# Prologue rework: layernorm and ReLU fused on the Scalar engine, first chunks double-buffered in W and E, column sum of h moved to TensorE

A Trainium2 kernel in raw Bass, reviewed for correctness before it was run.

## The reference

~~~python
import numpy as np
import jax
import jax.numpy as jnp
def _softmax(x, axis=-1):
    return jax.nn.softmax(x, axis=axis)
def _gelu(x):
    return jax.nn.gelu(x, approximate=True)
def _silu(x):
    return jax.nn.silu(x)
def _sigmoid(x):
    return jax.nn.sigmoid(x)
def _layernorm(x, axis=-1, eps=1e-5):
    m = jnp.mean(x, axis=axis, keepdims=True)
    v = jnp.var(x, axis=axis, keepdims=True)
    return (x - m) / jnp.sqrt(v + eps)
def _scatter_add(tgt, idx, src, axis=0):
    return tgt.at[idx].add(src)
def _segment_sum(src, seg, n):
    return jax.ops.segment_sum(src, seg, n)
kernel_name = 'mk_adj_preln_d1_adj_256_915fe2'
def setup_inputs(seed: int = 0):
    np.random.seed(seed)
    _w = jnp.asarray
    def _rec_inputs():
        import jax
        import jax.numpy as jnp
        _gk = jax.random.key(seed)
        x = -0.0005207 + 1.001 * jax.random.normal(jax.random.fold_in(_gk, 1), (8192, 256), jnp.float32)
        _w = (1.0 + jnp.arange(8192, dtype=jnp.float32)) ** -0.5
        _w = _w / _w.mean()
        _pij = jnp.clip(0.00195312 * _w[:, None] * _w[None, :], 0.0, 1.0)
        _a = jax.random.uniform(jax.random.fold_in(_gk, 2), (8192, 8192)) < _pij
        adj = _a.astype(jnp.int32)
        return x, adj
    x, adj = _rec_inputs()
    def _L0_gnn_setup():
        import jax, jax.numpy as jnp
        import numpy as np
        N, D = (8192, 256)
        NEG_BIG = -9000000000000000.0
        key = jax.random.key(seed)
        k1, k2, k3 = jax.random.split(key, 3)
        h = jax.random.normal(k1, (N, D), dtype=jnp.float32)
        adj = jax.random.randint(k2, (N, N), 0, 2, dtype=jnp.int32)
        bound = np.sqrt(6.0 / (2 * D + 1)).astype(np.float32)
        a = jax.random.uniform(k3, (2 * D, 1), dtype=jnp.float32, minval=-bound, maxval=bound)
        return {'h': h, 'adj': adj, 'a': a}
    _L0_gnn_all = _L0_gnn_setup()
    _L0_gnn_in = {k: v for k, v in _L0_gnn_all.items() if k in ('a', )}
    del _L0_gnn_all
    return {
        "x": x,
        "adj": adj,
        "L0_gnn_a": _L0_gnn_in["a"],
    }
def reference(x, adj, L0_gnn_a):
    import jax
    import jax.numpy as jnp
    def _L0_gnn_ref(h, adj, a):
        import jax, jax.numpy as jnp
        import numpy as np
        N, D = (8192, 256)
        NEG_BIG = -9000000000000000.0
        d = h.shape[1]
        h1 = h @ a[:d]
        h2 = h @ a[d:]
        e = jax.nn.leaky_relu(h1 + h2.T, negative_slope=0.01)
        attention = jnp.where(adj > 0, e, NEG_BIG)
        attention = jax.nn.softmax(attention, axis=1)
        return attention @ h
    h = jnp.maximum(_layernorm(x, axis=-1), 0.0)
    x = x + _L0_gnn_ref(h, adj, L0_gnn_a)
    return x
_drawn_inputs = setup_inputs
def setup_inputs(seed=0):
    import zlib
    import numpy as np
    out = dict(_drawn_inputs(seed))
    spreads = {}
    factors = {}
    for name, (base, spread) in spreads.items():
        noise = np.random.default_rng([zlib.crc32(name.encode()), seed]).standard_normal(out[name].shape)
        drawn = base * np.exp(spread * noise) if base else spread * noise
        out[name] = jnp.asarray(drawn.astype(out[name].dtype))
    for name, factor in factors.items():
        out[name] = (out[name] * factor).astype(out[name].dtype)
    return out
~~~

## The kernel before

This version passed the check below.

~~~python
import concourse.bass as bass
from concourse import mybir
from contextlib import ExitStack
def masked_graph_attention(nc, x, adj, a, out):
    f32, f32r, i32, i8 = mybir.dt.float32, mybir.dt.float32r, mybir.dt.int32, mybir.dt.int8
    f8 = mybir.dt.float8e5
    ALU = mybir.AluOpType
    ACT = mybir.ActivationFunctionType
    ds = bass.ds
    P = 128
    N, D = x.shape
    G = 4
    BLK = P * G
    NB = N // BLK
    NI = NB // 2
    NT = N // P
    CI, PI = 2, 4
    CB, PB = CI * NI, PI * NI
    NTOT = NB * NI
    PAIR = 2 * BLK
    WC = D + 2
    HL, LL = 4, 2
    PS = 320
    ENDING = {0: [0, 1], 1: [2], 2: [3], 3: []}
    EPS = 1e-5
    SLOPE = 0.01
    HEADROOM = 35.0
    x_v = x.rearrange("(c p e) d -> c p (e d)", p=P, e=G)
    out_v = out.rearrange("(c p e) d -> c p (e d)", p=P, e=G)
    adj_v = adj.rearrange("(b p t) j -> b p t j", p=P, t=G)
    a_row = a.rearrange("k o -> o k")
    ctx = ExitStack()
    with ctx:
        def sb(name, shape, dt):
            return ctx.enter_context(nc.sbuf_tensor(name, shape, dt))
        def pb(name, shape, dt):
            return ctx.enter_context(nc.psum_tensor(name, shape, dt))
        def sem(name):
            return ctx.enter_context(nc.semaphore(name))
        h_hi = sb("h_hi", [P, NT, WC], f32r)
        h_lo = sb("h_lo", [P, NT, WC], f32r)
        adj_in = sb("adj_in", [P, CI, G, BLK], i32)
        mask8 = sb("mask8", [P, CI, G, BLK], f8)
        mask_words = mask8[:, :, :, :].rearrange("p c t j -> p (c t j)").bitcast(f32).rearrange(
            "p (c t w) -> p c t w", c=CI, t=G)
        E = sb("E", [P, 2, PAIR], f32)
        W = sb("W", [P, 2, PAIR], f32)
        w_hi = sb("w_hi", [P, HL, PAIR], f32r)
        w_lo = sb("w_lo", [P, LL, PAIR], f32r)
        r_rep = sb("r_rep", [P, 2, BLK], f32)
        ident = sb("ident", [P, P], f32)
        ones = sb("ones", [P, P], f32)
        a_rep = r_rep[:, 1, 0:2 * D]
        xb = sb("xb", [P, G, D], f32)
        hb = sb("hb", [P, G, D], f32)
        hmean, hshare = hb[:, 0, :], hb[:, 1, :]
        rb_later = hb[:, 2:4, :].rearrange("p a (u i) -> p (a u) i", i=P)
        rb_first = W[:, 1, 0:BLK].rearrange("p (t i) -> p t i", t=G)
        stage = sb("stage", [P, G, WC], f32)
        hacc = stage[:, :, 0:D]
        r_all = sb("r_all", [P, NT], f32)
        q_all = sb("q_all", [P, NT], f32)
        bst = sb("bst", [P, G, 6], f32)
        mv = sb("mv", [P, G, 2], f32)
        rstd = sb("rstd", [P, G], f32)
        mhalf = sb("mhalf", [P, G], f32)
        h12 = sb("h12", [P, 2, G], f32)
        anorm = sb("anorm", [P, 2], f32)
        nshift = sb("nshift", [P, 2], f32)
        nsum = sb("nsum", [P, 1], f32)
        floor = sb("floor", [P, 1], f32)
        eps = sb("eps", [P, G], f32)
        d_now = sb("d_now", [P, G], f32)
        half = sb("half", [P, 2], f32)
        zrow = sb("zrow", [P, G], f32)
        den = sb("den", [P, G], f32)
        rinv = sb("rinv", [P, G], f32)
        acc = pb("acc", [P, G, 512], f32)
        T = pb("T", [P, CI, BLK], f32)
        T8 = T[:, :, :].rearrange("p c w -> p (c w)").bitcast(i8).rearrange("p (c i e) -> p c e i", c=CI, e=G)
        rep = pb("rep", [P, BLK], f32)
        hs_ps = pb("hs_ps", [P, 512], f32)
        junk = hs_ps[:, :].rearrange("p (u d) -> p u d", u=2)
        s_a = sem("a_loaded")
        s_adj = [sem(f"adj_loaded{i}") for i in range(CI)]
        s_x = sem("x_loaded")
        s_const = sem("constants_ready")
        s_pool = sem("pool_step")
        s_mask = sem("mask_ready")
        s_gate = sem("convert_gate")
        s_vgate = sem("aggregate_gate")
        s_T = sem("mask_transposed")
        s_e = sem("e_ready")
        s_w = sem("w_ready")
        s_hi = sem("hi_ready")
        s_lo = sem("lo_ready")
        s_lop = sem("lo_pool_ready")
        s_used = sem("pair_used")
        s_acc = sem("acc_done")
        s_free = sem("acc_evacuated")
        s_den = sem("den_step")
        s_rinv = sem("rinv_ready")
        s_fin = sem("finish_step")
        s_y = sem("rows_normalised")
        s_o = sem("out_ready")
        s_stored = sem("x_buffer_free")
        s_rb = sem("rb_ready")
        s_rep = sem("rep_ready")
        s_rr = sem("r_rep_ready")
        s_bn = sem("bn_done")
        s_st = sem("stats_ready")
        s_rs = sem("rstd_ready")
        s_z = sem("normed")
        s_h = sem("h_ready")
        s_dot = sem("row_sums_done")
        s_ex = sem("exps_ready")
        s_hacc = sem("hacc_done")
        s_g = sem("scaled_ready")
        s_hh = sem("h_hi_ready")
        s_hl = sem("h_lo_ready")
        s_ns = sem("nshift_ready")
        s_fl = sem("floor_ready")
        s_hp = sem("hsum_psum_ready")
        s_hs = sem("hsum_ready")
        block = ctx.enter_context(nc.Block())
        def run(eng, iteration):
            def one(b, first_block, last_block):
                iteration(b, 0, first_block, last_block, True, False)
                with eng.Fori(1, NI - 1) as it:
                    iteration(b, it, first_block, last_block, False, False)
                iteration(b, NI - 1, first_block, last_block, False, True)
            one(0, True, False)
            with eng.Fori(1, NB - 1) as b:
                one(b, False, False)
            one(NB - 1, False, True)
        @block.sync
        def _(sp):
            def load_x(c):
                sp.dma_start(xb[:, :, :].rearrange("p e d -> p (e d)"), x_v[c]).then_inc(s_x, 16)
            def load_adj(b, it, kc, wait):
                n = b * NI + it
                if wait:
                    sp.wait_ge(s_mask, n * CI + kc - 1)
                sp.dma_start(adj_in[:, kc, :, :], adj_v[b, :, :, ds((it * CI + kc) * BLK, BLK)]).then_inc(
                    s_adj[kc], 16)
            def iteration(b, it, first_block, last_block, first, last):
                for kc in range(CI):
                    if first_block:
                        c = it * CI + kc
                        if not (first and kc == 0):
                            sp.wait_ge(s_z, c)
                        load_x(c)
                        if first and kc == 0:
                            sp.dma_start(a_rep, a_row.partition_broadcast(P)).then_inc(s_a, 16)
                    load_adj(b, it, kc, not (first_block and first))
                if last and first_block:
                    sp.wait_ge(s_z, NB)
                    sp.sem_inc(s_stored, 16)
            run(sp, iteration)
            sp.wait_ge(s_stored, 16 * (NB + 1))
        @block.gpsimd
        def _(pool):
            nc.gpsimd.memset(ident[:], 0.0).then_inc(s_pool, 1)
            nc.gpsimd.memset(ones[:], 1.0)
            nc.gpsimd.memset(mhalf[:], -0.5)
            nc.gpsimd.memset(half[:], 0.5)
            nc.gpsimd.memset(eps[:], EPS)
            nc.gpsimd.memset(hacc, 0.0)
            nc.gpsimd.memset(h_hi[:, :, D + 1:WC].bitcast(f32), 0.0)
            nc.gpsimd.memset(h_lo[:, :, D + 1:WC].bitcast(f32), 0.0)
            pool.wait_ge(s_pool, 1)
            nc.gpsimd.affine_select(out=ident[:], in_=ident[:], compare_op=ALU.not_equal, fill=1.0, base=0,
                                    pattern=[[-1, P]], channel_multiplier=1).then_inc(s_const, 1)
            pool.wait_ge(s_const, 1)
            pool.wait_ge(s_dot, 2)
            nc.gpsimd.tensor_tensor(nshift[:], anorm[:], half[:], ALU.pow).then_inc(s_pool, 1)
            pool.wait_ge(s_pool, 2)
            nc.gpsimd.tensor_scalar(anorm[:], nshift[:], -(1.0 - SLOPE) * float(D) ** 0.5, HEADROOM,
                                    ALU.mult, ALU.add).then_inc(s_pool, 1)
            pool.wait_ge(s_pool, 3)
            nc.gpsimd.tensor_scalar(nshift[:], anorm[:], 0.0, None, ALU.min).then_inc(s_pool, 1)
            pool.wait_ge(s_pool, 4)
            nc.gpsimd.tensor_tensor(nsum[:], nshift[:, 0:1], nshift[:, 1:2], ALU.add).then_inc(s_ns, 1)
            def norm(c):
                pool.wait_ge(s_st, c + 1)
                if not isinstance(c, int) or c > 0:
                    pool.wait_ge(s_z, c)
                nc.gpsimd.tensor_tensor(rstd[:], mv[:, :, 1], eps[:], ALU.add).then_inc(s_pool, 1)
                pool.wait_ge(s_pool, 5 + c)
                nc.gpsimd.tensor_tensor(rstd[:], rstd[:], mhalf[:], ALU.pow).then_inc(s_rs, 1)
            def scale(c):
                pool.wait_ge(s_h, c + 1)
                nc.gpsimd.tensor_tensor(hacc, hacc, hb[:, :, :], ALU.add).then_inc(s_hacc, 1)
                pool.wait_ge(s_ex, c + 1)
                pool.wait_ge(s_hacc, c + 1)
                nc.gpsimd.tensor_tensor(hb[:, :, :], hb[:, :, :], d_now[:].unsqueeze(2).to_broadcast([P, G, D]),
                                        ALU.mult).then_inc(s_g, 1)
            def spread_r(b):
                if isinstance(b, int) and b == 0:
                    pool.wait_ge(s_ex, 1)
                else:
                    if isinstance(b, int) and b == 1:
                        pool.wait_ge(s_hl, NB)
                    pool.wait_ge(s_rep, b)
                pool.wait_ge(s_const, 1)
                rb = rb_first if isinstance(b, int) and b == 0 else rb_later
                nc.gpsimd.tensor_copy(rb, r_all[:, ds(G * b, G)].unsqueeze(2).to_broadcast([P, G, P])
                                      ).then_inc(s_rb, 1)
            def subtract(g, k, early):
                pool.wait_ge(s_hi, g + 1)
                if not early:
                    pool.wait_ge(s_used, g + 1 - LL)
                nc.gpsimd.tensor_tensor(w_lo[:, k % LL, PAIR - PS:PAIR], W[:, k % 2, PAIR - PS:PAIR],
                                        w_hi[:, k % HL, PAIR - PS:PAIR].bitcast(f32), ALU.subtract).then_inc(s_lop, 1)
            def finish(b, t):
                i = G * b + t
                if t == 0:
                    pool.wait_ge(s_x, 16 * (NB + b + 1))
                pool.wait_ge(s_y, i + 1)
                nc.gpsimd.tensor_tensor(xb[:, t, :], xb[:, t, :], stage[:, t, 0:D], ALU.add).then_inc(s_fin, 1)
                pool.wait_ge(s_fin, i + 1)
                nc.gpsimd.tensor_tensor(xb[:, t, :], xb[:, t, :], hshare, ALU.add).then_inc(s_o, 1)
            def iteration(b, it, first_block, last_block, first, last):
                n = b * NI + it
                if first and not last_block and first_block:
                    norm(0)
                    scale(0)
                    spread_r(0)
                    norm(1)
                    scale(1)
                if (last if first_block else first) and not last_block:
                    spread_r(b + 1)
                for k in range(PI):
                    if first_block and not last:
                        c = it * CI + k // 2 + 2
                        if k % 2 == 0:
                            norm(c)
                        else:
                            scale(c)
                    subtract(n * PI + k, k, first_block and first and k < LL)
                    if last and not first_block:
                        for t in ENDING[k]:
                            finish(b - 1, t)
            run(pool, iteration)
            for t in range(G):
                finish(NB - 1, t)
        @block.scalar
        def _(act):
            act.wait_ge(s_ns, 1)
            nc.scalar.activation(floor[:], nsum[:], ACT.Exp).then_inc(s_fl, 1)
            def relu(c):
                act.wait_ge(s_dot, 2 * G * (c + 1) + 2)
                hf = hb[:, :, :].rearrange("p e d -> p (e d)")
                nc.scalar.activation(hf, hf, ACT.Relu).then_inc(s_h, 1)
            def exps(c):
                k = ds(G * c, G)
                act.wait_ge(s_dot, 2 * G * (c + 1) + 2)
                nc.scalar.activation(r_all[:, k], h12[:, 0, :], ACT.Exp, bias=nshift[:, 0:1], scale=1.0 - SLOPE)
                nc.scalar.activation(q_all[:, k], h12[:, 1, :], ACT.Exp, bias=nshift[:, 1:2], scale=1.0 - SLOPE)
                nc.scalar.activation(d_now[:], h12[:, 1, :], ACT.Exp, scale=SLOPE).then_inc(s_ex, 1)
            def round_h(c):
                act.wait_ge(s_g, c + 1)
                act.wait_ge(s_ex, c + 1)
                nc.scalar.activation(h_hi[:, ds(G * c, G), 0:D], hb[:, :, :], ACT.Copy)
                nc.scalar.activation(h_hi[:, ds(G * c, G), D], d_now[:], ACT.Copy).then_inc(s_hh, 1)
            def convert(n, kc, wait):
                act.wait_ge(s_adj[kc], 16 * (n + 1))
                if wait:
                    act.wait_ge(s_T, n * CI + kc - 1)
                act.sem_inc(s_gate, 1)
                nc.scalar.activation(mask8[:, kc, :, :].rearrange("p t j -> p (t j)"),
                                     adj_in[:, kc, :, :].rearrange("p t j -> p (t j)"),
                                     ACT.Copy, bias=-0.5, scale=1.0, saturate=False).then_inc(s_mask, 1)
            def round_w(g, k, wait):
                act.wait_ge(s_w, g + 1)
                if wait:
                    act.wait_ge(s_used, g + 1 - HL)
                nc.scalar.activation(w_hi[:, k % HL, :], W[:, k % 2, :], ACT.Copy).then_inc(s_hi, 1)
            def copy_r(b):
                if isinstance(b, int) and b == 1:
                    act.wait_ge(s_dot, 2 * G * NB + 2)
                act.wait_ge(s_rep, b + 1)
                nc.scalar.activation(r_rep[:, b % 2, :], rep[:, :], ACT.Copy).then_inc(s_rr, 1)
            def evacuate(b):
                for t in range(G):
                    if t < G - 1:
                        act.wait_ge(s_acc, (G - 1) * b + t + 1)
                    else:
                        act.wait_ge(s_used, (b + 1) * PB)
                    if t == 0:
                        if isinstance(b, int) and b == 0:
                            act.wait_ge(s_hp, 1)
                        else:
                            act.wait_ge(s_o, G * b)
                    nc.scalar.activation(stage[:, t, :], acc[:, t, 0:WC], ACT.Copy).then_inc(s_free, 1)
            def normalise(b, t):
                i = G * b + t
                if t == 0:
                    act.wait_ge(s_rinv, b + 1)
                if not isinstance(b, int) or i > 0:
                    act.wait_ge(s_o, i)
                nc.scalar.activation(stage[:, t, 0:D], stage[:, t, 0:D], ACT.Copy, scale=rinv[:, t:t + 1])
                nc.scalar.activation(hshare, hmean, ACT.Copy, scale=zrow[:, t:t + 1]).then_inc(s_y, 1)
            def load_x_again(b):
                act.wait_ge(s_stored, 16 * (b + 1))
                act.dma_start(xb[:, :, :].rearrange("p e d -> p (e d)"), x_v[b]).then_inc(s_x, 16)
            def store(b):
                act.wait_ge(s_o, G * (b + 1))
                act.dma_start(out_v[b], xb[:, :, :].rearrange("p e d -> p (e d)")).then_inc(s_stored, 16)
            def iteration(b, it, first_block, last_block, first, last):
                n = b * NI + it
                if first_block and first:
                    for c in range(2):
                        exps(c)
                        relu(c)
                        if c == 0:
                            copy_r(0)
                        round_h(c)
                    convert(0, 0, False)
                for kc in range(CI):
                    if not (last_block and last and kc == 1):
                        convert(n + (kc + 1) // CI, (kc + 1) % CI, not (first_block and first and kc == 0))
                    for k in (2 * kc, 2 * kc + 1):
                        if last and first_block and k == 1:
                            copy_r(b + 1)
                            if first_block:
                                act.wait_ge(s_hp, 1)
                                nc.scalar.activation(hmean, hs_ps[:, 0:D], ACT.Copy, scale=1.0 / N
                                                     ).then_inc(s_hs, 1)
                        round_w(n * PI + k, k, not (first_block and first))
                        if last and not first_block:
                            for t in ENDING[k]:
                                normalise(b - 1, t)
                        if first_block and not last:
                            c = it * CI + kc + 2
                            if k % 2 == 0:
                                exps(c)
                                relu(c)
                            else:
                                round_h(c)
                        if first and not first_block and k == 1:
                            evacuate(b - 1)
                if last and not first_block:
                    store(b - 1)
                if first and not first_block:
                    load_x_again(b - 1)
                    if not last_block:
                        copy_r(b + 1)
            run(act, iteration)
            evacuate(NB - 1)
            load_x_again(NB - 1)
            for t in range(G):
                normalise(NB - 1, t)
            store(NB - 1)
        @block.vector
        def _(dve):
            def stats(c):
                dve.wait_ge(s_x, 16 * (c + 1))
                if not isinstance(c, int) or c > 0:
                    dve.wait_ge(s_rs, c)
                for e in range(G):
                    last = nc.vector.bn_stats(bst[:, e, :], xb[:, e, :])
                last.then_inc(s_bn, 1)
                dve.wait_ge(s_bn, c + 1)
                dve.sem_inc(s_vgate, 1)
                for e in range(G):
                    last = nc.vector.bn_aggr(mv[:, e, :], bst[:, e, :])
                last.then_inc(s_st, 1)
            def normalise(c):
                dve.wait_ge(s_rs, c + 1)
                dve.wait_ge(s_st, c + 1)
                if not isinstance(c, int) or c > 0:
                    dve.wait_ge(s_hh, c)
                    dve.wait_ge(s_hl, c)
                    dve.wait_ge(s_ex, c)
                for e in range(G):
                    last = nc.vector.tensor_scalar(hb[:, e, :], xb[:, e, :], mv[:, e, 0:1], rstd[:, e:e + 1],
                                                   ALU.subtract, ALU.mult)
                last.then_inc(s_z, 1)
                dve.wait_ge(s_z, c + 1)
                for e in range(G):
                    for j in range(2):
                        dve.wait_ge(s_dot, 2 * G * c + 2 * e + j + 1)
                        nc.vector.scalar_tensor_tensor(junk[:, j, :], hb[:, e, :], 0.0, a_rep[:, j * D:(j + 1) * D],
                                                       ALU.max, ALU.mult, accum_out=h12[:, j, e:e + 1]
                                                       ).then_inc(s_dot, 1)
            def rest_h(c):
                dve.wait_ge(s_hh, c + 1)
                nc.vector.tensor_tensor(h_lo[:, ds(G * c, G), D], d_now[:],
                                        h_hi[:, ds(G * c, G), D].bitcast(f32), ALU.subtract)
                nc.vector.tensor_tensor(h_lo[:, ds(G * c, G), 0:D], hb[:, :, :],
                                        h_hi[:, ds(G * c, G), 0:D].bitcast(f32), ALU.subtract).then_inc(s_hl, 1)
            def factors(b, c, g, k):
                if not isinstance(g, int) or g > 1:
                    dve.wait_ge(s_w, g - 1)
                for u in range(2):
                    e = 2 * (k % 2) + u
                    last = nc.vector.tensor_scalar(E[:, k % 2, u * BLK:(u + 1) * BLK], r_rep[:, b % 2, :],
                                                   q_all[:, ds(G * c + e, 1)], floor[:], ALU.mult, ALU.max)
                last.then_inc(s_e, 1)
            def weights(c_tot, g, k, wait):
                dve.wait_ge(s_T, c_tot + 1)
                dve.wait_ge(s_e, g + 1)
                if wait:
                    dve.wait_ge(s_lo, g - 1)
                    dve.wait_ge(s_lop, g - 1)
                kc = k // 2
                e0 = 2 * (k % 2)
                nc.vector.scalar_tensor_tensor(W[:, k % 2, :].rearrange("p (e i) -> p e i", e=2),
                                               T8[:, kc, e0:e0 + 2, :], 0.0,
                                               E[:, k % 2, :].rearrange("p (e i) -> p e i", e=2),
                                               ALU.is_gt, ALU.mult).then_inc(s_w, 1)
            def subtract(g, k, early):
                dve.wait_ge(s_hi, g + 1)
                if not early:
                    dve.wait_ge(s_used, g + 1 - LL)
                nc.vector.tensor_tensor(w_lo[:, k % LL, 0:PAIR - PS], W[:, k % 2, 0:PAIR - PS],
                                        w_hi[:, k % HL, 0:PAIR - PS].bitcast(f32), ALU.subtract).then_inc(s_lo, 1)
            def denominators(b):
                dve.wait_ge(s_free, G * (b + 1))
                if not isinstance(b, int) or b > 0:
                    dve.wait_ge(s_y, G * b)
                nc.vector.tensor_scalar(zrow[:], stage[:, :, D], 0.0, None, ALU.is_equal).then_inc(s_den, 1)
                dve.wait_ge(s_den, 2 * b + 1)
                nc.vector.tensor_tensor(den[:], zrow[:], stage[:, :, D], ALU.add).then_inc(s_den, 1)
                dve.wait_ge(s_den, 2 * b + 2)
                nc.vector.reciprocal(rinv[:], den[:]).then_inc(s_rinv, 1)
            dve.wait_ge(s_a, 16)
            for j in range(2):
                nc.vector.scalar_tensor_tensor(junk[:, j, :], a_rep[:, j * D:(j + 1) * D], 1.0,
                                               a_rep[:, j * D:(j + 1) * D], ALU.mult, ALU.mult,
                                               accum_out=anorm[:, j:j + 1]).then_inc(s_dot, 1)
            for c in range(2):
                stats(c)
                normalise(c)
                rest_h(c)
            dve.wait_ge(s_fl, 1)
            dve.wait_ge(s_rr, 1)
            factors(0, 0, 0, 0)
            def iteration(b, it, first_block, last_block, first, last):
                n = b * NI + it
                for k in range(PI):
                    kc = k // 2
                    g = n * PI + k
                    c = it * CI + kc
                    prologue = first_block and not last
                    if prologue and k % 2 == 0:
                        stats(c + 2)
                    if not (first_block and first and k < 2):
                        subtract(g - 2, (k + 2) % 4, first_block and first)
                    if k < PI - 1:
                        factors(b, it * CI + (k + 1) // 2, g + 1, k + 1)
                    elif not last:
                        factors(b, it * CI + CI, g + 1, 0)
                    elif not last_block:
                        dve.wait_ge(s_rr, b + 2)
                        factors(b + 1, 0, g + 1, 0)
                    weights(n * CI + kc, g, k, not (first_block and first and k < 2))
                    if prologue and k % 2 == 0:
                        normalise(c + 2)
                    if prologue and k % 2 == 1:
                        rest_h(c + 2)
                if first and not first_block:
                    denominators(b - 1)
            run(dve, iteration)
            for k in range(2, 4):
                subtract(NTOT * PI - 4 + k, k, False)
            denominators(NB - 1)
        @block.tensor
        def _(pe):
            pe.wait_ge(s_const, 1)
            def transpose_mask(n, kc, wait):
                g = n * CI + kc
                pe.wait_ge(s_mask, g + 1)
                if wait:
                    pe.wait_ge(s_w, 2 * (g - 1))
                for t in range(G):
                    last = nc.tensor.transpose(T[:, kc, t * P:(t + 1) * P], mask_words[:, kc, t, :], ident[:])
                last.then_inc(s_T, 1)
            def lay_out_r(b):
                pe.wait_ge(s_rb, b + 1)
                if not isinstance(b, int) or b > 0:
                    pe.wait_ge(s_rr, b)
                rb = rb_first if isinstance(b, int) and b == 0 else rb_later
                for t in range(G):
                    last = nc.tensor.transpose(rep[:, t * P:(t + 1) * P], rb[:, t, :], ident[:])
                last.then_inc(s_rep, 1)
            def products(b, c, g, k, start, stop, fresh):
                pe.wait_ge(s_hi, g + 1)
                pe.wait_ge(s_lo, g + 1)
                pe.wait_ge(s_lop, g + 1)
                for t in range(G):
                    if start and not fresh:
                        pe.wait_ge(s_free, G * (b - 1) + t + 1)
                    for u in range(2):
                        tile = G * c + 2 * (k % 2) + u
                        cols = slice(u * BLK + t * P, u * BLK + (t + 1) * P)
                        rhs_hi = h_hi[:, ds(tile, 1), :].rearrange("p o w -> p (o w)")
                        rhs_lo = h_lo[:, ds(tile, 1), :].rearrange("p o w -> p (o w)")
                        nc.tensor.matmul(acc[:, t, 0:WC], w_hi[:, k % HL, cols], rhs_hi,
                                         start=start and u == 0, stop=False)
                        nc.tensor.matmul(acc[:, t, 0:WC], w_hi[:, k % HL, cols], rhs_lo, start=False, stop=False)
                        last = nc.tensor.matmul(acc[:, t, 0:WC], w_lo[:, k % LL, cols], rhs_hi,
                                                start=False, stop=stop and u == 1)
                    if stop and t < G - 1:
                        last.then_inc(s_acc, 1)
                last.then_inc(s_used, 1)
            def iteration(b, it, first_block, last_block, first, last):
                n = b * NI + it
                if first_block and first:
                    lay_out_r(0)
                    transpose_mask(0, 0, False)
                    transpose_mask(0, 1, False)
                if last and first_block:
                    lay_out_r(b + 1)
                    if first_block:
                        pe.wait_ge(s_hacc, NB)
                        for e in range(G):
                            mm = nc.tensor.matmul(hs_ps[:, 0:D], ones[:], stage[:, e, 0:D],
                                                  start=(e == 0), stop=(e == G - 1))
                        mm.then_inc(s_hp, 1)
                for k in range(PI):
                    kc = k // 2
                    c = it * CI + kc
                    if first_block:
                        pe.wait_ge(s_hl, c + 1)
                    products(b, c, n * PI + k, k, first and k == 0, last and k == PI - 1, first_block)
                    if k % 2 == 0 and not (last_block and last):
                        transpose_mask(n + 1, kc, True)
                    if k == 1 and first and not first_block and not last_block:
                        lay_out_r(b + 1)
            run(pe, iteration)
_INS = ['x', 'adj', 'L0_gnn_a']
def kernel(**inputs):
    import numpy as _np
    import concourse.bacc as _bacc
    from concourse import mybir as _mybir
    from concourse.bass_utils import run_bass_kernel_spmd as _run
    nc = _bacc.Bacc("TRN2", target_bir_lowering=False, num_devices=1)
    arrays, args = {}, []
    for name in _INS:
        v = _np.ascontiguousarray(inputs[name])
        arrays[f"in_{name}_dram"] = v
        args.append(nc.dram_tensor(f"in_{name}_dram", v.shape, _mybir.dt.from_np(v.dtype), kind="ExternalInput").ap())
    shape = inputs["x"].shape
    args.append(nc.dram_tensor("out_dram", shape, _mybir.dt.from_np(_np.dtype("float32")), kind="ExternalOutput").ap())
    masked_graph_attention(nc, *args)
    r = _run(nc, [arrays], core_ids=[0])
    return r.results[0]["out_dram"]
~~~

## The change

The rework shortens the first-block prologue that builds h, its exponential scores and the hi/lo split. Layernorm and ReLU become one Scalar activation per row group, with `rstd` as scale and `shift = -mean*rstd` as bias. The scaling by `d_now` is folded into the rounding and remainder steps, and the column sum of h is accumulated by TensorE in `hs_ps` rather than on GpSimd. Chunk 1 borrows the idle halves `W[:, 0, :]` and `E[:, 1, :]`, so that it can be loaded and normalised alongside chunk 0.

~~~diff
--- before.py
+++ after.py
@@ -25,8 +25,9 @@
     EPS = 1e-5
     SLOPE = 0.01
     HEADROOM = 35.0
     x_v = x.rearrange("(c p e) d -> c p (e d)", p=P, e=G)
+    x_w = x.rearrange("(c p e) d -> c p e d", p=P, e=G)
     out_v = out.rearrange("(c p e) d -> c p (e d)", p=P, e=G)
     adj_v = adj.rearrange("(b p t) j -> b p t j", p=P, t=G)
     a_row = a.rearrange("k o -> o k")
     ctx = ExitStack()
@@ -52,18 +53,22 @@
         ones = sb("ones", [P, P], f32)
         a_rep = r_rep[:, 1, 0:2 * D]
         xb = sb("xb", [P, G, D], f32)
         hb = sb("hb", [P, G, D], f32)
+        x_bufs = {1: W[:, 0, :].rearrange("p (e d) -> p e d", e=G)}
+        h_bufs = {1: E[:, 1, :].rearrange("p (e d) -> p e d", e=G)}
         hmean, hshare = hb[:, 0, :], hb[:, 1, :]
         rb_later = hb[:, 2:4, :].rearrange("p a (u i) -> p (a u) i", i=P)
         rb_first = W[:, 1, 0:BLK].rearrange("p (t i) -> p t i", t=G)
         stage = sb("stage", [P, G, WC], f32)
-        hacc = stage[:, :, 0:D]
         r_all = sb("r_all", [P, NT], f32)
         q_all = sb("q_all", [P, NT], f32)
         bst = sb("bst", [P, G, 6], f32)
         mv = sb("mv", [P, G, 2], f32)
         rstd = sb("rstd", [P, G], f32)
+        nmean = sb("nmean", [P, G], f32)
+        shift = sb("shift", [P, G], f32)
+        zeros = sb("zeros", [P, G], f32)
         mhalf = sb("mhalf", [P, G], f32)
         h12 = sb("h12", [P, 2, G], f32)
         anorm = sb("anorm", [P, 2], f32)
         nshift = sb("nshift", [P, 2], f32)
@@ -79,12 +84,13 @@
         T = pb("T", [P, CI, BLK], f32)
         T8 = T[:, :, :].rearrange("p c w -> p (c w)").bitcast(i8).rearrange("p (c i e) -> p c e i", c=CI, e=G)
         rep = pb("rep", [P, BLK], f32)
         hs_ps = pb("hs_ps", [P, 512], f32)
-        junk = hs_ps[:, :].rearrange("p (u d) -> p u d", u=2)
+        junk = rep[:, :].rearrange("p (u d) -> p u d", u=2)
         s_a = sem("a_loaded")
         s_adj = [sem(f"adj_loaded{i}") for i in range(CI)]
         s_x = sem("x_loaded")
+        s_x1 = sem("x1_loaded")
         s_const = sem("constants_ready")
         s_pool = sem("pool_step")
         s_mask = sem("mask_ready")
         s_gate = sem("convert_gate")
@@ -110,18 +116,15 @@
         s_bn = sem("bn_done")
         s_st = sem("stats_ready")
         s_rs = sem("rstd_ready")
         s_z = sem("normed")
-        s_h = sem("h_ready")
         s_dot = sem("row_sums_done")
         s_ex = sem("exps_ready")
-        s_hacc = sem("hacc_done")
-        s_g = sem("scaled_ready")
+        s_hsum = sem("h_summed")
         s_hh = sem("h_hi_ready")
         s_hl = sem("h_lo_ready")
         s_ns = sem("nshift_ready")
         s_fl = sem("floor_ready")
-        s_hp = sem("hsum_psum_ready")
         s_hs = sem("hsum_ready")
         block = ctx.enter_context(nc.Block())
         def run(eng, iteration):
             def one(b, first_block, last_block):
@@ -135,9 +138,15 @@
             one(NB - 1, False, True)
         @block.sync
         def _(sp):
             def load_x(c):
-                sp.dma_start(xb[:, :, :].rearrange("p e d -> p (e d)"), x_v[c]).then_inc(s_x, 16)
+                if isinstance(c, int):
+                    if c >= 2:
+                        sp.wait_ge(s_z, 1 if c == 2 else c)
+                    sp.dma_start(x_bufs.get(c, xb[:, :, :]), x_w[c]).then_inc(s_x1 if c == 1 else s_x, 16)
+                else:
+                    sp.wait_ge(s_z, c)
+                    sp.dma_start(xb[:, :, :], x_w[c]).then_inc(s_x, 16)
             def load_adj(b, it, kc, wait):
                 n = b * NI + it
                 if wait:
                     sp.wait_ge(s_mask, n * CI + kc - 1)
@@ -146,10 +155,8 @@
             def iteration(b, it, first_block, last_block, first, last):
                 for kc in range(CI):
                     if first_block:
                         c = it * CI + kc
-                        if not (first and kc == 0):
-                            sp.wait_ge(s_z, c)
                         load_x(c)
                         if first and kc == 0:
                             sp.dma_start(a_rep, a_row.partition_broadcast(P)).then_inc(s_a, 16)
                     load_adj(b, it, kc, not (first_block and first))
@@ -164,9 +171,9 @@
             nc.gpsimd.memset(ones[:], 1.0)
             nc.gpsimd.memset(mhalf[:], -0.5)
             nc.gpsimd.memset(half[:], 0.5)
             nc.gpsimd.memset(eps[:], EPS)
-            nc.gpsimd.memset(hacc, 0.0)
+            nc.gpsimd.memset(zeros[:], 0.0)
             nc.gpsimd.memset(h_hi[:, :, D + 1:WC].bitcast(f32), 0.0)
             nc.gpsimd.memset(h_lo[:, :, D + 1:WC].bitcast(f32), 0.0)
             pool.wait_ge(s_pool, 1)
             nc.gpsimd.affine_select(out=ident[:], in_=ident[:], compare_op=ALU.not_equal, fill=1.0, base=0,
@@ -185,17 +192,13 @@
                 pool.wait_ge(s_st, c + 1)
                 if not isinstance(c, int) or c > 0:
                     pool.wait_ge(s_z, c)
                 nc.gpsimd.tensor_tensor(rstd[:], mv[:, :, 1], eps[:], ALU.add).then_inc(s_pool, 1)
-                pool.wait_ge(s_pool, 5 + c)
-                nc.gpsimd.tensor_tensor(rstd[:], rstd[:], mhalf[:], ALU.pow).then_inc(s_rs, 1)
-            def scale(c):
-                pool.wait_ge(s_h, c + 1)
-                nc.gpsimd.tensor_tensor(hacc, hacc, hb[:, :, :], ALU.add).then_inc(s_hacc, 1)
-                pool.wait_ge(s_ex, c + 1)
-                pool.wait_ge(s_hacc, c + 1)
-                nc.gpsimd.tensor_tensor(hb[:, :, :], hb[:, :, :], d_now[:].unsqueeze(2).to_broadcast([P, G, D]),
-                                        ALU.mult).then_inc(s_g, 1)
+                nc.gpsimd.tensor_tensor(nmean[:], zeros[:], mv[:, :, 0], ALU.subtract)
+                pool.wait_ge(s_pool, 2 * c + 5)
+                nc.gpsimd.tensor_tensor(rstd[:], rstd[:], mhalf[:], ALU.pow).then_inc(s_pool, 1)
+                pool.wait_ge(s_pool, 2 * c + 6)
+                nc.gpsimd.tensor_tensor(shift[:], nmean[:], rstd[:], ALU.mult).then_inc(s_rs, 1)
             def spread_r(b):
                 if isinstance(b, int) and b == 0:
                     pool.wait_ge(s_ex, 1)
                 else:
@@ -214,30 +217,26 @@
                                         w_hi[:, k % HL, PAIR - PS:PAIR].bitcast(f32), ALU.subtract).then_inc(s_lop, 1)
             def finish(b, t):
                 i = G * b + t
                 if t == 0:
-                    pool.wait_ge(s_x, 16 * (NB + b + 1))
+                    pool.wait_ge(s_x, 16 * (NB + b))
                 pool.wait_ge(s_y, i + 1)
                 nc.gpsimd.tensor_tensor(xb[:, t, :], xb[:, t, :], stage[:, t, 0:D], ALU.add).then_inc(s_fin, 1)
                 pool.wait_ge(s_fin, i + 1)
                 nc.gpsimd.tensor_tensor(xb[:, t, :], xb[:, t, :], hshare, ALU.add).then_inc(s_o, 1)
             def iteration(b, it, first_block, last_block, first, last):
                 n = b * NI + it
                 if first and not last_block and first_block:
                     norm(0)
-                    scale(0)
+                    norm(1)
                     spread_r(0)
-                    norm(1)
-                    scale(1)
                 if (last if first_block else first) and not last_block:
                     spread_r(b + 1)
                 for k in range(PI):
                     if first_block and not last:
                         c = it * CI + k // 2 + 2
                         if k % 2 == 0:
                             norm(c)
-                        else:
-                            scale(c)
                     subtract(n * PI + k, k, first_block and first and k < LL)
                     if last and not first_block:
                         for t in ENDING[k]:
                             finish(b - 1, t)
@@ -247,22 +246,34 @@
         @block.scalar
         def _(act):
             act.wait_ge(s_ns, 1)
             nc.scalar.activation(floor[:], nsum[:], ACT.Exp).then_inc(s_fl, 1)
-            def relu(c):
-                act.wait_ge(s_dot, 2 * G * (c + 1) + 2)
-                hf = hb[:, :, :].rearrange("p e d -> p (e d)")
-                nc.scalar.activation(hf, hf, ACT.Relu).then_inc(s_h, 1)
+            def h_rows(c):
+                h = h_bufs.get(c, hb) if isinstance(c, int) else hb
+                xs = x_bufs.get(c, xb) if isinstance(c, int) else xb
+                act.wait_ge(s_rs, c + 1)
+                if not isinstance(c, int) or c > 1:
+                    act.wait_ge(s_hl, 1 if isinstance(c, int) and c == 2 else c)
+                    act.wait_ge(s_hsum, 1 if isinstance(c, int) and c == 2 else c)
+                for e in range(G):
+                    last = nc.scalar.activation(h[:, e, :], xs[:, e, :], ACT.Relu, bias=shift[:, e:e + 1],
+                                                scale=rstd[:, e:e + 1])
+                last.then_inc(s_z, 1)
             def exps(c):
                 k = ds(G * c, G)
                 act.wait_ge(s_dot, 2 * G * (c + 1) + 2)
+                if not isinstance(c, int) or c > 0:
+                    act.wait_ge(s_hl, c)
+                nc.scalar.activation(d_now[:], h12[:, 1, :], ACT.Exp, scale=SLOPE)
                 nc.scalar.activation(r_all[:, k], h12[:, 0, :], ACT.Exp, bias=nshift[:, 0:1], scale=1.0 - SLOPE)
-                nc.scalar.activation(q_all[:, k], h12[:, 1, :], ACT.Exp, bias=nshift[:, 1:2], scale=1.0 - SLOPE)
-                nc.scalar.activation(d_now[:], h12[:, 1, :], ACT.Exp, scale=SLOPE).then_inc(s_ex, 1)
+                nc.scalar.activation(q_all[:, k], h12[:, 1, :], ACT.Exp, bias=nshift[:, 1:2], scale=1.0 - SLOPE
+                                     ).then_inc(s_ex, 1)
             def round_h(c):
-                act.wait_ge(s_g, c + 1)
+                h = h_bufs.get(c, hb) if isinstance(c, int) else hb
                 act.wait_ge(s_ex, c + 1)
-                nc.scalar.activation(h_hi[:, ds(G * c, G), 0:D], hb[:, :, :], ACT.Copy)
+                for e in range(G):
+                    nc.scalar.activation(h_hi[:, ds(G * c + e, 1), 0:D].rearrange("p o d -> p (o d)"), h[:, e, :],
+                                         ACT.Copy, scale=d_now[:, e:e + 1])
                 nc.scalar.activation(h_hi[:, ds(G * c, G), D], d_now[:], ACT.Copy).then_inc(s_hh, 1)
             def convert(n, kc, wait):
                 act.wait_ge(s_adj[kc], 16 * (n + 1))
                 if wait:
@@ -287,11 +298,9 @@
                         act.wait_ge(s_acc, (G - 1) * b + t + 1)
                     else:
                         act.wait_ge(s_used, (b + 1) * PB)
                     if t == 0:
-                        if isinstance(b, int) and b == 0:
-                            act.wait_ge(s_hp, 1)
-                        else:
+                        if not isinstance(b, int) or b > 0:
                             act.wait_ge(s_o, G * b)
                     nc.scalar.activation(stage[:, t, :], acc[:, t, 0:WC], ACT.Copy).then_inc(s_free, 1)
             def normalise(b, t):
                 i = G * b + t
@@ -309,36 +318,36 @@
                 act.dma_start(out_v[b], xb[:, :, :].rearrange("p e d -> p (e d)")).then_inc(s_stored, 16)
             def iteration(b, it, first_block, last_block, first, last):
                 n = b * NI + it
                 if first_block and first:
-                    for c in range(2):
-                        exps(c)
-                        relu(c)
-                        if c == 0:
-                            copy_r(0)
-                        round_h(c)
+                    h_rows(0)
+                    h_rows(1)
+                    exps(0)
+                    round_h(0)
                     convert(0, 0, False)
+                    copy_r(0)
+                    exps(1)
+                    round_h(1)
                 for kc in range(CI):
                     if not (last_block and last and kc == 1):
                         convert(n + (kc + 1) // CI, (kc + 1) % CI, not (first_block and first and kc == 0))
                     for k in (2 * kc, 2 * kc + 1):
                         if last and first_block and k == 1:
                             copy_r(b + 1)
                             if first_block:
-                                act.wait_ge(s_hp, 1)
+                                act.wait_ge(s_hsum, NB)
+                                act.wait_ge(s_hl, NB)
                                 nc.scalar.activation(hmean, hs_ps[:, 0:D], ACT.Copy, scale=1.0 / N
                                                      ).then_inc(s_hs, 1)
+                        if first_block and not last and k % 2 == 1:
+                            exps(it * CI + kc + 2)
+                            round_h(it * CI + kc + 2)
                         round_w(n * PI + k, k, not (first_block and first))
                         if last and not first_block:
                             for t in ENDING[k]:
                                 normalise(b - 1, t)
-                        if first_block and not last:
-                            c = it * CI + kc + 2
-                            if k % 2 == 0:
-                                exps(c)
-                                relu(c)
-                            else:
-                                round_h(c)
+                        if first_block and not last and k % 2 == 0:
+                            h_rows(it * CI + kc + 2)
                         if first and not first_block and k == 1:
                             evacuate(b - 1)
                 if last and not first_block:
                     store(b - 1)
@@ -354,43 +363,45 @@
             store(NB - 1)
         @block.vector
         def _(dve):
             def stats(c):
-                dve.wait_ge(s_x, 16 * (c + 1))
+                xs = x_bufs.get(c, xb) if isinstance(c, int) else xb
+                if isinstance(c, int) and c == 1:
+                    dve.wait_ge(s_x1, 16)
+                else:
+                    dve.wait_ge(s_x, 16 if isinstance(c, int) and c == 0 else 16 * c)
                 if not isinstance(c, int) or c > 0:
                     dve.wait_ge(s_rs, c)
                 for e in range(G):
-                    last = nc.vector.bn_stats(bst[:, e, :], xb[:, e, :])
+                    last = nc.vector.bn_stats(bst[:, e, :], xs[:, e, :])
                 last.then_inc(s_bn, 1)
                 dve.wait_ge(s_bn, c + 1)
                 dve.sem_inc(s_vgate, 1)
                 for e in range(G):
                     last = nc.vector.bn_aggr(mv[:, e, :], bst[:, e, :])
                 last.then_inc(s_st, 1)
-            def normalise(c):
-                dve.wait_ge(s_rs, c + 1)
-                dve.wait_ge(s_st, c + 1)
+            def scores(c):
+                h = h_bufs.get(c, hb) if isinstance(c, int) else hb
+                dve.wait_ge(s_z, c + 1)
                 if not isinstance(c, int) or c > 0:
-                    dve.wait_ge(s_hh, c)
-                    dve.wait_ge(s_hl, c)
                     dve.wait_ge(s_ex, c)
-                for e in range(G):
-                    last = nc.vector.tensor_scalar(hb[:, e, :], xb[:, e, :], mv[:, e, 0:1], rstd[:, e:e + 1],
-                                                   ALU.subtract, ALU.mult)
-                last.then_inc(s_z, 1)
-                dve.wait_ge(s_z, c + 1)
                 for e in range(G):
                     for j in range(2):
                         dve.wait_ge(s_dot, 2 * G * c + 2 * e + j + 1)
-                        nc.vector.scalar_tensor_tensor(junk[:, j, :], hb[:, e, :], 0.0, a_rep[:, j * D:(j + 1) * D],
-                                                       ALU.max, ALU.mult, accum_out=h12[:, j, e:e + 1]
+                        nc.vector.scalar_tensor_tensor(junk[:, j, :], h[:, e, :], 1.0, a_rep[:, j * D:(j + 1) * D],
+                                                       ALU.mult, ALU.mult, accum_out=h12[:, j, e:e + 1]
                                                        ).then_inc(s_dot, 1)
             def rest_h(c):
+                h = h_bufs.get(c, hb) if isinstance(c, int) else hb
                 dve.wait_ge(s_hh, c + 1)
                 nc.vector.tensor_tensor(h_lo[:, ds(G * c, G), D], d_now[:],
                                         h_hi[:, ds(G * c, G), D].bitcast(f32), ALU.subtract)
-                nc.vector.tensor_tensor(h_lo[:, ds(G * c, G), 0:D], hb[:, :, :],
-                                        h_hi[:, ds(G * c, G), 0:D].bitcast(f32), ALU.subtract).then_inc(s_hl, 1)
+                for e in range(G):
+                    tile = ds(G * c + e, 1)
+                    last = nc.vector.scalar_tensor_tensor(
+                        h_lo[:, tile, 0:D].rearrange("p o d -> p (o d)"), h[:, e, :], d_now[:, e:e + 1],
+                        h_hi[:, tile, 0:D].rearrange("p o d -> p (o d)").bitcast(f32), ALU.mult, ALU.subtract)
+                last.then_inc(s_hl, 1)
             def factors(b, c, g, k):
                 if not isinstance(g, int) or g > 1:
                     dve.wait_ge(s_w, g - 1)
                 for u in range(2):
@@ -429,24 +440,24 @@
             for j in range(2):
                 nc.vector.scalar_tensor_tensor(junk[:, j, :], a_rep[:, j * D:(j + 1) * D], 1.0,
                                                a_rep[:, j * D:(j + 1) * D], ALU.mult, ALU.mult,
                                                accum_out=anorm[:, j:j + 1]).then_inc(s_dot, 1)
-            for c in range(2):
-                stats(c)
-                normalise(c)
-                rest_h(c)
+            stats(0)
+            stats(1)
+            scores(0)
+            rest_h(0)
             dve.wait_ge(s_fl, 1)
             dve.wait_ge(s_rr, 1)
             factors(0, 0, 0, 0)
+            scores(1)
+            rest_h(1)
             def iteration(b, it, first_block, last_block, first, last):
                 n = b * NI + it
                 for k in range(PI):
                     kc = k // 2
                     g = n * PI + k
                     c = it * CI + kc
                     prologue = first_block and not last
-                    if prologue and k % 2 == 0:
-                        stats(c + 2)
                     if not (first_block and first and k < 2):
                         subtract(g - 2, (k + 2) % 4, first_block and first)
                     if k < PI - 1:
                         factors(b, it * CI + (k + 1) // 2, g + 1, k + 1)
@@ -454,13 +465,15 @@
                         factors(b, it * CI + CI, g + 1, 0)
                     elif not last_block:
                         dve.wait_ge(s_rr, b + 2)
                         factors(b + 1, 0, g + 1, 0)
+                    if first_block and k % 2 == 0 and (not last or k == 0) and not (first and k == 0):
+                        rest_h(c + 1)
+                    if prologue and k % 2 == 0:
+                        stats(c + 2)
+                    if prologue and k % 2 == 1:
+                        scores(c + 2)
                     weights(n * CI + kc, g, k, not (first_block and first and k < 2))
-                    if prologue and k % 2 == 0:
-                        normalise(c + 2)
-                    if prologue and k % 2 == 1:
-                        rest_h(c + 2)
                 if first and not first_block:
                     denominators(b - 1)
             run(dve, iteration)
             for k in range(2, 4):
@@ -484,8 +497,15 @@
                 rb = rb_first if isinstance(b, int) and b == 0 else rb_later
                 for t in range(G):
                     last = nc.tensor.transpose(rep[:, t * P:(t + 1) * P], rb[:, t, :], ident[:])
                 last.then_inc(s_rep, 1)
+            def sum_h(c, start, stop):
+                h = h_bufs.get(c, hb) if isinstance(c, int) else hb
+                pe.wait_ge(s_z, c + 1)
+                for e in range(G):
+                    last = nc.tensor.matmul(hs_ps[:, 0:D], ones[:], h[:, e, :], start=start and e == 0,
+                                            stop=stop and e == G - 1, skip_group_check=True)
+                last.then_inc(s_hsum, 1)
             def products(b, c, g, k, start, stop, fresh):
                 pe.wait_ge(s_hi, g + 1)
                 pe.wait_ge(s_lo, g + 1)
                 pe.wait_ge(s_lop, g + 1)
@@ -509,21 +529,19 @@
                 n = b * NI + it
                 if first_block and first:
                     lay_out_r(0)
                     transpose_mask(0, 0, False)
+                    sum_h(0, True, False)
                     transpose_mask(0, 1, False)
+                    sum_h(1, False, False)
                 if last and first_block:
                     lay_out_r(b + 1)
-                    if first_block:
-                        pe.wait_ge(s_hacc, NB)
-                        for e in range(G):
-                            mm = nc.tensor.matmul(hs_ps[:, 0:D], ones[:], stage[:, e, 0:D],
-                                                  start=(e == 0), stop=(e == G - 1))
-                        mm.then_inc(s_hp, 1)
                 for k in range(PI):
                     kc = k // 2
                     c = it * CI + kc
                     if first_block:
+                        if not last and k % 2 == 0:
+                            sum_h(c + 2, False, False)
                         pe.wait_ge(s_hl, c + 1)
                     products(b, c, n * PI + k, k, first and k == 0, last and k == PI - 1, first_block)
                     if k % 2 == 0 and not (last_block and last):
                         transpose_mask(n + 1, kc, True)
~~~

## The check

The check is the build for the chip, then a run in the instruction-level simulator with its race detector on. The run must end, and the outputs must be finite and agree with the reference within bounds. The ways it can end:

A. it passes
B. a data race: two accesses to the same memory (SBUF, PSUM or DRAM) that nothing orders, a PSUM bank conflict among them
C. a semaphore race: a wait that different increments can meet, or an increment or clear that is not ordered with a wait and can change what the wait sees
D. deadlock or hang: instructions wait on each other for ever, whether the build finds the cycle, the simulator stops, or the run times out
E. NaN or inf turns up in an output or on the way
F. wrong values: finite, but they differ from the reference by more than the check allows
G. a read of memory that was never written or still holds another tile's data, or an access out of bounds
H. the build refuses the kernel: no space, an operand or instruction that the hardware rules do not allow, or a check of the builder such as low-precision accumulation
I. the chip stops the program with an error

## The review, before the run

**Borrowed buffer E[:, 1, :] (least trusted).** `h_bufs` puts h of chunk 1 in `E[:, 1, :]`. `h_rows(1)` writes it on Scalar. It is read by `scores(1)` and `rest_h(1)` on Vector, `round_h(1)` on Scalar, and now `sum_h(1)` on TensorE.

The next writer is Vector at it=0, k=0: `factors(b, it * CI + (k + 1) // 2, g + 1, k + 1)`, that is g=1, k=1. It writes `E[:, k % 2, ...]`, which is `E[:, 1]`. Its only guard is `if not isinstance(g, int) or g > 1`, which is skipped for g=1.

Vector has already waited on `s_z` 2, `s_ex` 1, `s_rr` 1 and `s_hh` 2. Of TensorE's work these cover only `lay_out_r(0)`, through `s_rep` and `s_rr`. Vector never waits on `s_hsum`, and its first `s_T` wait is in `weights(0)`, after this write.

The likely timing is also bad. TensorE runs `transpose_mask(0, 1, False)` before `sum_h(1, False, False)`, so it needs `s_mask` 2. That comes from `convert(0, 1)`, which Scalar issues only after `round_h(1)`. By the Trainium skill's page "ScalarE: Activation LUTs", 2048 elements take about 1.9 µs. Meanwhile Vector, released by `s_hh` 2, runs the short `rest_h(1)` and then overwrites `E[:, 1]`. The sum may therefore read factors instead of h. Nothing orders the pair.

**hb at the end of block 0.** `spread_r(1)` on GpSimd writes `rb_later = hb[:, 2:4, :]` after `s_hl` 16, `s_rep` 1 and `s_const`. `sum_h(15)` on TensorE reads `hb`, and `spread_r(1)` has no `s_hsum` wait.

GpSimd's last TensorE evidence is `s_used` 26, from `subtract(27)`. That covers products 0..25, while `sum_h(15)` is issued after product 25. The chain behind `s_hl` 16 does not include it either. This is a second unordered pair. The write of `hmean` is correctly guarded by `s_hsum` and `s_hl` at NB.

**W[:, 0, :] as x buffer.** `stats(1)` and `h_rows(1)` read it. `weights(0)` writes it after `scores(1)` waited for `s_z` 2. Safe. `rb_first` uses the other half.

**junk moved to rep.** `scores(0)` ends before `s_ex` 1, hence before `spread_r(0)` and `lay_out_r(0)`. `scores(1)` follows Vector's `s_rr` 1 wait, so `copy_r(0)` has finished. `scores(15)` precedes `s_hl` 16, hence `lay_out_r(1)`. No bank conflict.

**hs_ps.** It has its own bank, one start at chunk 0, 64 accumulating matmuls, and its only reader waits for `s_hsum` 16. `stop` is never set, but `skip_group_check=True` is passed.

**Counts.** `s_x` receives chunks 0 and 2..15, so 15 loads. `stats(c)` waits 16c for c≥2, and `finish` waits 16*(NB+b), which is 256 at b=0. All match. `s_pool` stands at 4 after setup, and `norm(c)` then reaches 2c+5 and 2c+6. Matches.

**Small tiles.** `rstd` and `shift` are reused after `s_z` c, `h12` after `s_ex` c, and `d_now` after `s_hl` c. `h_rows(2)` waits `s_hl` 1 and `s_hsum` 1, which is right because chunk 1 lives in E. Later chunks wait for c. Safe.

**Progress.** Walking it=0 and the start of it=1 through all engines gives no cycle: `h_rows(3)` needs `rest_h(2)`, `sum_h(2)` and `norm(3)`, each reachable before `scores(3)`.

**Shapes and numerics.** `h_hi[:, ds(...), 0:D].rearrange("p o d -> p (o d)")` merges a size-one dimension and should build. ReLU(rstd·x − mean·rstd) equals the reference. `stage` needs no memset, since `evacuate` writes it first. A spoiled `hs_ps` reaches the output only through rows with no neighbours (`zrow`), so a value comparison could largely miss it; a race detector should not.

Chances: A 3%, B 90%, C 1%, D 1%, E 0.5%, F 1.5%, G 0.5%, H 2%, I 0.5%.

Forecast: B

## The result

The version failed with a data race.

~~~text
RaceCondition: Single-core race (core 0)
WRITE(E) without proper synchronization with prior op READ(E) which is DVE instruction #43, but this WRITE is only synchronized with DVE instructions through #41.
Prior Instruction I-1371 : DVE TensorScalarPtr out=[dt.float32r@h_lo_set+1032:[[16512, 128], [1, 256]]] in=[dt.float32@E_set+1024:[[2048, 128], [1, 256]], dt.float32@d_now_set:[[4, 128], [1, 1]], dt.float32@h_hi_set+1032:[[16512, 128], [1, 256]]] op0=AluOpType.mult reverse0=False op1=AluOpType.subtract reverse1=False apply_transpose=False is_tensor_scalar_addr=False is_scalar_tensor_tensor=True is_tensor_tensor_scan=False negate_second_output=False 
Current Instruction I-1375 : DVE TensorScalarPtr out=[dt.float32@E_set+1024:[[2048, 128], [1, 512]]] in=[dt.float32@r_rep_set:[[1024, 128], [1, 512]], dt.float32@q_all_set+2:[[64, 128], [1, 1]], dt.float32@floor_set:[[1, 128], [1, 1]]] op0=AluOpType.mult reverse0=False op1=AluOpType.max reverse1=False apply_transpose=False is_tensor_scalar_addr=False is_scalar_tensor_tensor=False is_tensor_tensor_scan=False negate_second_output=False 
~~~

## The repair

A later version passed the same check. Against the failing version:

~~~diff
--- before.py
+++ after.py
@@ -204,6 +204,7 @@
                 else:
                     if isinstance(b, int) and b == 1:
                         pool.wait_ge(s_hl, NB)
+                        pool.wait_ge(s_hsum, NB)
                     pool.wait_ge(s_rep, b)
                 pool.wait_ge(s_const, 1)
                 rb = rb_first if isinstance(b, int) and b == 0 else rb_later
@@ -404,6 +405,9 @@
             def factors(b, c, g, k):
                 if not isinstance(g, int) or g > 1:
                     dve.wait_ge(s_w, g - 1)
+                elif g == 1:
+                    dve.wait_ge(s_hl, 2)
+                    dve.wait_ge(s_hsum, 2)
                 for u in range(2):
                     e = 2 * (k % 2) + u
                     last = nc.vector.tensor_scalar(E[:, k % 2, u * BLK:(u + 1) * BLK], r_rep[:, b % 2, :],
@@ -415,6 +419,9 @@
                 if wait:
                     dve.wait_ge(s_lo, g - 1)
                     dve.wait_ge(s_lop, g - 1)
+                elif k == 0:
+                    dve.wait_ge(s_z, 2)
+                    dve.wait_ge(s_st, 2)
                 kc = k // 2
                 e0 = 2 * (k % 2)
                 nc.vector.scalar_tensor_tensor(W[:, k % 2, :].rearrange("p (e i) -> p e i", e=2),
@@ -531,8 +538,8 @@
                     lay_out_r(0)
                     transpose_mask(0, 0, False)
                     sum_h(0, True, False)
+                    sum_h(1, False, False)
                     transpose_mask(0, 1, False)
-                    sum_h(1, False, False)
                 if last and first_block:
                     lay_out_r(b + 1)
                 for k in range(PI):
~~~

## Which parts matter

Each of these was run through the same check:

- the repair without its part at lines 418 to 418 (from `kc = k // 2`) of the failing version: passed the check
- the repair without its part at lines 534 to 535 (from `transpose_mask(0, 1, False)`) of the failing version: passed the check
- only the part of the repair at lines 407 to 407 (from `for u in range(2):`) of the failing version: failed with a data race ("RaceCondition: Single-core race (core 0) / WRITE(hb) without proper synchronization with prior op READ(hb) which is PE instruction #751, but this WRITE is only synchronized with PE instructions through #748. / Prior Instruction I-2699 :  PE Matmult out=[dt.float32@hs_ps_set:[[512, 128], [1, 256]]] in=[dt.float32@hb_set+512:[[1024, 128], [1, 256]], dt.float32@ones_set:[[128, 128], [1, 128]]] start_tensor_calc=False stop_tensor_calc=False tile_size=(128, 128) tile_position=(0, 0) ")
- the repair without its part at lines 207 to 207 (from `pool.wait_ge(s_rep, b)`) of the failing version: failed with a data race ("RaceCondition: Single-core race (core 0) / WRITE(hb) without proper synchronization with prior op READ(hb) which is PE instruction #751, but this WRITE is only synchronized with PE instructions through #748. / Prior Instruction I-2701 :  PE Matmult out=[dt.float32@hs_ps_set:[[512, 128], [1, 256]]] in=[dt.float32@hb_set+512:[[1024, 128], [1, 256]], dt.float32@ones_set:[[128, 128], [1, 128]]] start_tensor_calc=False stop_tensor_calc=False tile_size=(128, 128) tile_position=(0, 0) ")
- only the part of the repair at lines 207 to 207 (from `pool.wait_ge(s_rep, b)`) of the failing version: failed with a data race, as before
- only the part of the repair at lines 418 to 418 (from `kc = k // 2`) of the failing version: failed with a data race, as before

## Why

**The fault.** The change lends `E[:, 1, :]` to chunk 1 through `h_bufs = {1: E[:, 1, :]...}`. The guard that protects a half of `E` from its next writer was left as it stood in `factors`: `if not isinstance(g, int) or g > 1: dve.wait_ge(s_w, g - 1)`. For g=1 it waits on nothing. Before the change that was right, because the first write to this half had no earlier reader.

**How the message arises.** Counting Vector instructions from 1, without waits and `sem_inc`, gives:
- the two `anorm` sums are #1–2;
- `stats(0)` and `stats(1)` are #3–18;
- `scores(0)` is #19–26;
- `rest_h(0)` is #27–31;
- `factors(0, 0, 0, 0)` is #32–33;
- `scores(1)` is #34–41;
- `rest_h(1)` is #42–46.

So #43 is the first `scalar_tensor_tensor` of `rest_h(1)`. Its output `h_lo+1032` is tile 4 of width 258, and it reads `E_set+1024`, the first row group of chunk 1.

The current instruction writes 512 elements at `E_set+1024` and reads `q_all+2`. That is `factors` with g=1, k=1, u=0, at k=0 of the first trip.

The bound "through #41" comes from the `s_hh` wait in `rest_h(1)`. Before `round_h(1)` can raise `s_hh` to 2, `exps(1)` waits for `s_dot` 18, which is the last increment of `scores(1)`. No later wait on Vector before the write covers the remainder instructions. The unordered pair is therefore two Vector instructions. Program order alone does not satisfy the checker.

**Two further readers.** `sum_h(1)` on TensorE reads the same half, and Vector has no `s_hsum` wait, so by the code that pair is open too. No run shown reports it.

`hb` has another race, which runs do show. `spread_r(1)` writes `rb_later` (`hb[:, 2:4, :]`) without waiting for `sum_h(15)`. TensorE's count is 20 instructions before the `k` loop of trip 0, 6 × 112 for trips 0–5, then 4 + 24 + 4 + 24 in trip 6, which gives 748. `sum_h(15)` is #749–752, and #751 is row group 2. GpSimd's last evidence is `s_used` 26, awaited in `subtract(27)` and raised by #748, exactly as that message says.

**What the repair does.**
- The wait in `factors` for g=1 on `s_hl` 2 and `s_hsum` 2 cures the reported race. `s_hl` 2 is raised by the last instruction of `rest_h(1)`, and `s_hsum` 2 by the last matmul of `sum_h(1)`. With only this part, the `E` message is gone and the `hb` race appears.
- `pool.wait_ge(s_hsum, NB)` in `spread_r` cures the `hb` race. Without it the check fails there. With it alone, the `E` race remains as before.
- The `s_z` and `s_st` waits in `weights` are not needed: the repair passes without them. `scores(1)` already waits for `s_z` 2, which lies behind `s_rs` 2 and so behind `s_st` 2.
- Issuing `sum_h(1)` before `transpose_mask(0, 1)` is not needed either: the repair passes without it. It may shorten the new wait; its effect on time is not run.

Both needed parts order real readers before real writers, so they do not merely silence the check.

**Not settled.** The two waits inside `factors` were not run separately. By the code neither stands in for the other: TensorE's sum does not follow `rest_h(1)`, and `rest_h(1)` does not follow the sum. The repair without its part in `factors`, and the two needed parts without both of the others together, are not run; that the part in `factors` is needed beside all the others follows from the code.

## On a chip

The pair in the message may do no harm on a chip: the Trainium skill's page "VectorE: DVE Perf Modes" measures stale same-engine reads after a write, but nothing shown measures a write after a read. The TensorE pairs on `E` and `hb` could do harm, since the engines run independently: a late `sum_h` would add factors or `r` values into `hs_ps`, and by the code that reaches the output through `hmean` for rows where `zrow` is 1. How likely this is was not run.

## The review in hindsight

The forecast was right. The deciding step was to follow `E[:, 1, :]` to its next writer and see that the guard in `factors` "is skipped for g=1". That is the very write in the message.

The reader it called unordered is not the reported one. It wrote that Vector "runs the short `rest_h(1)` and then overwrites `E[:, 1]`", without asking whether program order on Vector is enough. The code argues against that. In `factors`, `dve.wait_ge(s_w, g - 1)` is a Vector wait on a semaphore that Vector itself raises in `weights`, for this same reuse of `E`. No wait on `s_hl` 2 stands between `rest_h(1)` and the write.

The second pair was confirmed closely. "GpSimd's last TensorE evidence is `s_used` 26" matches the #748 in the `hb` message. Calling `W[:, 0, :]` safe also held, since the repair passes without its extra waits there.

## What to carry to other kernels

When a change lends a buffer to a new user, list every new reader on every engine. Then look at the buffer's next writer in its first trips, where guards such as `g > 1` are skipped because there used to be nothing to wait for. Count the writer's own engine among the readers: the race detector here did not accept program order between two Vector instructions and wanted a semaphore wait that covers the reader. One missing wait can hide another, as the `hb` race appeared only once the `E` race was gone.
